# A change to a kernel

A Trainium2 kernel in raw Bass. Each change is traced through the code before it is run; then its result is given, and at the end why.

## The inputs

The reference program's inputs, by name, type and shape:

~~~text
x: float32 [128, 64, 128]
adj: int32 [128, 64, 64]
L0_gnn_W: float32 [128, 128]
L0_gnn_a: float32 [1, 256]
L0_ffn_Wq_pk: float32 [128, 1024]
L0_ffn_pk_keys: float32 [2, 128, 8, 64]
L0_ffn_Wq: float32 [128, 1024]
L0_ffn_keys_table: float32 [131072, 128]
L0_ffn_values_table: float32 [131072, 128]
L0_ffn_Wo: float32 [1024, 128]
L1_gnn_W_msg: float32 [128, 128]
L1_gnn_W_upd: float32 [128, 128]
L1_gnn_bias: float32 [128]
L1_ffn_attention_mask: float32 [8, 1, 1, 2048]
L1_ffn_wr: float32 [128, 1]
L1_ffn_br: float32 [1]
L1_ffn_w1: float32 [128, 512]
L1_ffn_b1: float32 [512]
L1_ffn_w2: float32 [512, 128]
L1_ffn_b2: float32 [128]
~~~

## The kernel

This version passes the check below. Parts that the changes do not touch are left out, as marked.

~~~python
from contextlib import ExitStack
import numpy as np
import concourse.bass as bass
from concourse import mybir
ALU = mybir.AluOpType
ACT = mybir.ActivationFunctionType
AX = mybir.AxisListType
F32 = mybir.dt.float32
U32 = mybir.dt.uint32
U8 = mybir.dt.uint8
I32 = mybir.dt.int32
P = 128
G = 64
D = 128
H = 8
TOPK = 16
NKEY = 128
DK = 64
HID = 512
HC = HID // P
KEPT = 31
SLOTS = 4
ROW_GROUPS = ((0, 5), (5, 11), (11, TOPK))
NG = len(ROW_GROUPS)
SIDE_HEAD = H - 1
SIDE = 5
SIDE_GROUPS = ((SIDE, 9), (9, 13), (13, TOPK))
ROW_BYTES = 2 * D * 4
SP_FETCHES = ([(j, q, q + 32) for j in (0, 1) for q in range(0, P, 32)]
              + [(4, 0, 32), (4, 32, 64), (4, 64, 96), (4, 96, 112)])
ACT_FETCHES = ([(j, q, q + 16) for j in (2, 3) for q in (0, 16)]
               + [(j, q, q + 12) for j in (2, 3) for q in range(32, P, 12)] + [(4, 112, P)])
SP_ROWS = sum(q1 - q0 for _, q0, q1 in SP_FETCHES)
ACT_ROWS = sum(q1 - q0 for _, q0, q1 in ACT_FETCHES)
assert SP_ROWS + ACT_ROWS == SIDE * P
TURNS = H * NG
HALF = HC // 2
QUAD = 4
EPS = 1e-5
NEG_EDGE = -1.0e9
NEG_CAUSAL = -1.0e30
NEG_TAKEN = -3.0e38
GELU_C = 1.5957691216057308
GELU_A = 0.044715
BLOCKS = ((0, 1, 0, 8), (1, 1, 0, 4), (2, 2, 0, 2), (4, 4, 0, 1),
          (0, 1, 8, 8), (1, 1, 4, 4), (2, 2, 2, 3), (4, 4, 1, 2), (8, 8, 0, 1))
CAND = sum(ni * nj for _, ni, _, nj in BLOCKS)
NEAR = sum(ni * nj for _, ni, _, nj in BLOCKS[:4])
PLACE = 2.0 ** 15
class Tile:
    def __init__(self, i, p):
        self.i, self.p, self.n = i, p, i * 2 + p
    def next(self):
        return Tile(self.i, 1) if self.p == 0 else Tile(self.i + 1, 0)
    def prev(self):
        return Tile(self.i, 0) if self.p == 1 else Tile(self.i - 1, 1)
class Steps:
    def __init__(self, eng, sem):
        self.eng, self.sem, self.count = eng, sem, 0
    def mark(self, ins):
        self.count += 1
        ins.then_inc(self.sem, 1)
    def settle(self):
        self.eng.wait_ge(self.sem, self.count)
    def then(self, ins):
        self.mark(ins)
        self.settle()
    def restart(self):
        self.settle()
        self.eng.sem_clear(self.sem)
        self.count = 0
def pool_groups(h):
    return SIDE_GROUPS if h == SIDE_HEAD else ROW_GROUPS
def build(nc, x, adj, gat_wT, gat_a, wq_pk, keysT, wq, table, wo, w_msg, w_upd, bias, wr, br, w1, b1, w2, b2, out):
    TILES = x.shape[0] // P
    ctx = ExitStack()
    with ctx:
        def sb(name, shape, dt=F32):
            return ctx.enter_context(nc.sbuf_tensor(name, shape, dt))
        def bank(name):
            return ctx.enter_context(nc.psum_tensor(name, [P, 4, P], F32))
        def sem(name):
            return ctx.enter_context(nc.semaphore(name))
        def sems(name, n):
            return [sem(f"{name}{i}") for i in range(n)]
        ident = sb("ident", [P, P])
        ident_g = sb("ident_g", [P, G])
        before_g = sb("before_g", [P, G])
        before = sb("before", [P, P])
        causal = sb("causal", [P, P])
        neg_edge = sb("neg_edge", [P, G])
        place_i = sb("place_i", [P, CAND], I32)
        place = sb("place", [P, CAND])
        head_i = sb("head_i", [P, H], I32)
        head_row = sb("head_row", [P, H])
        gat_w_sb = sb("gat_w_sb", [P, D])
        a_cols = sb("a_cols", [P, 2])
        a_left = sb("a_left", [P, P])
        a_right = sb("a_right", [P, P])
        wq_pk_sb = sb("wq_pk_sb", [P, 2 * H * DK])
        keys_sb = sb("keys_sb", [P, H, 2, NKEY])
        wq_sb = sb("wq_sb", [P, H * D])
        wo_sb = sb("wo_sb", [P, H, D])
        w_msg_sb = sb("w_msg_sb", [P, D])
        w_upd_sb = sb("w_upd_sb", [P, D])
        bias_sb = sb("bias_sb", [P, D])
        wr_col = sb("wr_col", [P, 1])
        wr_sb = sb("wr_sb", [P, P])
        br_sb = sb("br_sb", [P, 1])
        w1_sb = sb("w1_sb", [P, HID])
        b1_sb = sb("b1_sb", [P, HC])
        w2_sb = sb("w2_sb", [P, HC, D])
        b2_sb = sb("b2_sb", [P, D])
        x_in = sb("x_in", [P, 2, D])
        adj_in = sb("adj_in", [P, 2, G], I32)
        adj_f = sb("adj_f", [P, 2, P])
        x1 = sb("x1", [P, 2, D])
        qT = sb("qT", [P, 2, H, P])
        row_idx = sb("row_idx", [P, 2, H, TOPK], U32)
        row_w = sb("row_w", [P, 2, H, TOPK])
        out_sb = sb("out_sb", [P, 2, D])
        ln_stats = sb("ln_stats", [P, 4, 6])
        ln_mv = sb("ln_mv", [P, 4, 2])
        ln_ve = sb("ln_ve", [P, 4])
        ln_log = sb("ln_log", [P, 4])
        ln_r0 = sb("ln_r0", [P, 4])
        ln_c = sb("ln_c", [P, 4])
        ln_r = sb("ln_r", [P, 4])
        xn = sb("xn", [P, 4, D])
        xnT = sb("xnT", [P, 4, P])
        gh_sb = sb("gh_sb", [P, D])
        ghT_sb = sb("ghT_sb", [P, P])
        no_edge = sb("no_edge", [P, G], I32)
        edge_raw = sb("edge_raw", [P, G])
        edge = sb("edge", [P, G])
        gat_negmax = sb("gat_negmax", [P, 1])
        gat_sum = sb("gat_sum", [P, 1])
        gat_rsum = sb("gat_rsum", [P, 1])
        gat_p = sb("gat_p", [P, P])
        gat_pT_sb = sb("gat_pT_sb", [P, P])
        qpT = sb("qpT", [P, H, P])
        best = sb("best", [P, 2 * QUAD, 2, TOPK])
        best_u = sb("best_u", [P, QUAD, 2, TOPK], U32)
        left = sb("left", [P, 4, NKEY])
        pair_left = sb("pair_left", [P, QUAD, CAND])
        top_s = sb("top_s", [P, QUAD, TOPK])
        top_u = sb("top_u", [P, QUAD, TOPK], U32)
        top_place = sb("top_place", [P, QUAD, TOPK])
        apart = sb("apart", [P, QUAD, TOPK // 2, CAND])
        row_f = sb("row_f", [P, QUAD, TOPK])
        top_d = sb("top_d", [P, QUAD, TOPK])
        top_e = sb("top_e", [P, QUAD, TOPK])
        top_sum = sb("top_sum", [P, QUAD])
        top_rsum = sb("top_rsum", [P, QUAD])
        rows = sb("rows", [P, SLOTS, TOPK, 2 * D])
        side = sb("side", [P, 2, SIDE, 2 * D])
        side_f = sb("side_f", [P, SIDE])
        side_at = sb("side_at", [SIDE, 2, P], U32)
        table_bytes = table.bitcast(U8).flatten()
        diag = sb("diag", [P, 2, TOPK, P])
        kT_sb = sb("kT_sb", [P, 2, P])
        kv_sb = sb("kv_sb", [P, 4, 2 * D])
        at_sm = sb("at_sm", [P, 2, P])
        at_negmax = sb("at_negmax", [P, 2])
        at_sum = sb("at_sum", [P, 2])
        at_rsum = sb("at_rsum", [P, 2])
        at_p = sb("at_p", [P, 2, P])
        at_pn = sb("at_pn", [P, 2, P])
        at_pT_sb = sb("at_pT_sb", [P, 2, P])
        at_oT_sb = sb("at_oT_sb", [P, H, P])
        x2 = sb("x2", [P, D])
        x3 = sb("x3", [P, D])
        mh_sb = sb("mh_sb", [P, D + 1])
        deg_c = sb("deg_c", [P, 3])
        upd_b = sb("upd_b", [P, D])
        node_sum = sb("node_sum", [P, D])
        wts = sb("wts", [P, G])
        wts_tmp = sb("wts_tmp", [P, G])
        own_w = sb("own_w", [P, 1])
        rank_gt = sb("rank_gt", [P, 1])
        rank_eq = sb("rank_eq", [P, 1])
        rank = sb("rank", [P, 1])
        scale_w = sb("scale_w", [P, 1])
        hid = sb("hid", [P, HC, P])
        hid_q = sb("hid_q", [P, HC, P])
        hid_a = sb("hid_a", [P, HC, P])
        hid_e = sb("hid_e", [P, HC, P])
        hid_g = sb("hid_g", [P, HC, P])
        y_sb = sb("y_sb", [P, D])
        ps_kv = [bank(f"ps_kv{i}") for i in range(2)]
        ps_sim = [bank(f"ps_sim{i}") for i in range(2)]
        ps_at = bank("ps_at")
        ps_c = bank("ps_c")
        ps_hid = bank("ps_hid")
        ps_pair = ctx.enter_context(nc.psum_tensor("ps_pair", [P, 2 * QUAD, G], F32))
        gat_consts_loaded = sem("gat_consts_loaded")
        consts_loaded = sem("consts_loaded")
        consts_made = sem("consts_made")
        consts_spread = sem("consts_spread")
        x_loaded = sems("x_loaded", 2)
        adj_loaded = sems("adj_loaded", 2)
        inputs_used = sem("inputs_used")
        stored = sems("stored", 2)
        var_ready = sems("var_ready", 4)
        rstd_ready = sems("rstd_ready", 4)
        xn_ready = sems("xn_ready", 4)
        xnT_psum = sems("xnT_psum", 4)
        xnT_ready = sems("xnT_ready", 4)
        gat_h = sem("gat_h")
        gat_h_sb = sem("gat_h_sb")
        gat_e = sem("gat_e")
        gat_e_sb = sem("gat_e_sb")
        gat_max = sem("gat_max")
        gat_exp = sem("gat_exp")
        gat_pT = sem("gat_pT")
        gat_pT_done = sem("gat_pT_done")
        gat_o = sem("gat_o")
        q_psum = sem("q_psum")
        q_copied = sem("q_copied")
        sim_ready = sem("sim_ready")
        sim_used = sem("sim_used")
        top_ready = sem("top_ready")
        top_exp = sem("top_exp")
        choice_ready = sem("choice_ready")
        rows_landed = [sems(f"rows_landed{h}_", NG) for h in range(H)]
        side_cols = sem("side_cols")
        side_psum = sem("side_psum")
        side_ready = sem("side_ready")
        sp_landed = sems("sp_landed", 2)
        act_landed = sems("act_landed", 2)
        side_done = sem("side_done")
        side_go = sem("side_go")
        pool_go = sem("pool_go")
        diag_ready = sem("diag_ready")
        kv_done = sem("kv_done")
        kv_copied = sem("kv_copied")
        at_kT = sem("at_kT")
        at_kT_done = sem("at_kT_done")
        at_s = sem("at_s")
        at_max = sem("at_max")
        at_exp = sem("at_exp")
        at_norm = sem("at_norm")
        at_pT = sem("at_pT")
        at_pT_done = sem("at_pT_done")
        at_oT = sem("at_oT")
        at_oT_done = sem("at_oT_done")
        mem_out = sem("mem_out")
        msg_h = sem("msg_h")
        msg_h_sb = sem("msg_h_sb")
        msg_sum = sem("msg_sum")
        ffn_in = sem("ffn_in")
        hid_ready = sem("hid_ready")
        hid_square = sem("hid_square")
        gelu_arg = sem("gelu_arg")
        gelu_exp = sem("gelu_exp")
        gelu_ready = sem("gelu_ready")
        ffn_out = sem("ffn_out")
        out_ready = sem("out_ready")
        vec_steps = sem("vec_steps")
        vec_go = sem("vec_go")
        act_steps = sem("act_steps")
        GAT_CONSTS = [(a_cols[:, :], gat_a), (gat_w_sb[:, :], gat_wT)]
        CONSTS = [
            (wq_pk_sb[:, :], wq_pk), (keys_sb[0:DK, :, 0, :], keysT[0:DK]), (keys_sb[DK:P, :, 1, :], keysT[DK:P]),
            (wq_sb[:, :], wq), (wo_sb[:, :, :], wo.rearrange("(h d) n -> d h n", d=D)),
            (w_msg_sb[:, :], w_msg), (w_upd_sb[:, :], w_upd), (bias_sb[:, :], bias.partition_broadcast(P)),
            (wr_col[:, :], wr), (br_sb[:, :], br.partition_broadcast(P)), (w1_sb[:, :], w1),
            (b1_sb[:, :], b1), (w2_sb[:, :, :], w2.rearrange("(c p) n -> p c n", p=P)),
            (b2_sb[:, :], b2.partition_broadcast(P)),
        ]
        MEMSETS = 10
        POOL_CONSTS = MEMSETS + 3
        SPREAD = 10
        T_NORM0, T_PROJECT, T_EDGES, T_SOFTMAX, T_MIX, T_NORM1, T_QUERIES = 1, 2, 3, 4, 5, 6, 7
        T_WO, T_NORM2, T_MESSAGES, T_SUMS, T_NORM3, T_HIDDEN, T_OUT = 4, 9, 10, 11, 12, 13, 15
        T_SIMS = (8, 9, 11, 13)
        T_MORE_QUERIES = (20, 21)
        T_KEYS = (8, 10, 12, 14)
        T_PAIRS = (12, 16)
        T_SIDE = 20
        T_FETCHES = tuple(range(21))
        def pair_at(prev, t, turn):
            k = turn // 6 - 1
            return (t, k, turn % 6) if k >= 0 else (prev, H // 2 - 1, turn % 6)
        block = ctx.enter_context(nc.Block())
        def addresses(kind, t, j, q0, q1):
            _, picks = nc.values_load_multi_w_load_instructions(
                side_at[j:j + 1, t.p, q0:q1], engines=(kind,), min_val=0, max_val=(H * NKEY * NKEY - 1) * ROW_BYTES,
                skip_runtime_bounds_check_because="it is made of two keys' numbers and a head's")
            return picks
        def fetch(queue, t, j, q, at):
            return queue.dma_start(side[q:q + 1, t.p, j, :].bitcast(U8), table_bytes[bass.ds(at, ROW_BYTES)].unsqueeze(0))
        @block.sync
        def _(sp):
            def load(t):
                sp.dma_start(x_in[:, t.p, :], x[bass.ds(t.n * P, P), :]).then_inc(x_loaded[t.p], 16)
                sp.dma_start(adj_in[:, t.p, :], adj[bass.ds(t.n * P, P), :]).then_inc(adj_loaded[t.p], 16)
            def side_rows(t):
                sp.wait_ge(side_ready, t.n + 1)
                sp.wait_ge(side_done, t.n + 1)
                sp.sem_inc(side_go, 1)
                for j, q0, q1 in SP_FETCHES:
                    picks = addresses(mybir.EngineType.SP, t, j, q0, q1)
                    for q in range(q0, q1):
                        fetch(sp, t, j, q, picks[q - q0]).then_inc(sp_landed[t.p], 16)
            def load_after(t):
                sp.wait_ge(inputs_used, t.n + 1)
                load(Tile(t.i + 1, t.p))
            def store(t):
                sp.wait_ge(out_ready, t.n + 1)
                sp.dma_start(out[bass.ds(t.n * P, P), :], out_sb[:, t.p, :]).then_inc(stored[t.p], 16)
            sp.sem_inc(stored[0], 16)
            sp.sem_inc(stored[1], 16)
            load(Tile(0, 0))
            for dst, src in GAT_CONSTS:
                sp.dma_start(dst, src).then_inc(gat_consts_loaded, 16)
            sp.wait_ge(consts_made, 1)
            for dst, src in CONSTS:
                sp.dma_start(dst, src).then_inc(consts_loaded, 16)
            load(Tile(0, 1))
            load_after(Tile(0, 0))
            side_rows(Tile(0, 0))
            load_after(Tile(0, 1))
            side_rows(Tile(0, 1))
            with sp.Fori(0, TILES // 2 - 2) as i:
                load_after(Tile(i + 1, 0))
                store(Tile(i, 0))
                side_rows(Tile(i + 1, 0))
                load_after(Tile(i + 1, 1))
                store(Tile(i, 1))
                side_rows(Tile(i + 1, 1))
            for p in range(2):
                store(Tile(TILES // 2 - 2, p))
                side_rows(Tile(TILES // 2 - 1, p))
            for p in range(2):
                store(Tile(TILES // 2 - 1, p))
            for p in range(2):
                sp.wait_ge(stored[p], 16 * (TILES // 2 + 1))
        @block.gpsimd
        def _(pool):
            pool.memset(keys_sb[:, :, :, :], 0.0).then_inc(consts_made, 1)
            pool.memset(ident[:, :], 0.0).then_inc(consts_made, 1)
            pool.memset(causal[:, :], 0.0).then_inc(consts_made, 1)
            pool.memset(before[:, :], 1.0).then_inc(consts_made, 1)
            pool.memset(neg_edge[:, :], NEG_EDGE).then_inc(consts_made, 1)
            pool.memset(adj_f[:, :, :], 0.0).then_inc(consts_made, 1)
            pool.memset(gat_p[:, :], 0.0).then_inc(consts_made, 1)
            pool.memset(mh_sb[:, D:D + 1], 1.0).then_inc(consts_made, 1)
            pool.iota(place_i[:, :], [[1, CAND]], base=0, channel_multiplier=0).then_inc(consts_made, 1)
            pool.iota(head_i[:, :], [[1, H]], base=0, channel_multiplier=0).then_inc(consts_made, 1)
            pool.wait_ge(consts_made, MEMSETS)
            pool.affine_select(out=ident[:, :], in_=ident[:, :], compare_op=ALU.not_equal, fill=1.0, base=0,
                               pattern=[[-1, P]], channel_multiplier=1).then_inc(consts_made, 1)
            pool.affine_select(out=before[:, :], in_=before[:, :], compare_op=ALU.is_gt, fill=0.0, base=0,
                               pattern=[[-1, P]], channel_multiplier=1).then_inc(consts_made, 1)
            pool.affine_select(out=causal[:, :], in_=causal[:, :], compare_op=ALU.is_ge, fill=NEG_CAUSAL, base=0,
                               pattern=[[-1, P]], channel_multiplier=1).then_inc(consts_made, 1)
            def gathers(t):
                for h in range(H):
                    slot = h % SLOTS
                    if h % QUAD == 0:
                        pool.wait_ge(choice_ready, t.n * 2 + h // QUAD + 1)
                    pool.wait_ge(kv_done, t.n * H + h + 1)
                    pool.sem_inc(pool_go, 1)
                    for group, (j0, j1) in enumerate(pool_groups(h)):
                        for j in range(j0, j1):
                            pool.indirect_dma_start(
                                out=rows[:, slot, j, :], out_offset=None, in_=table,
                                in_offset=bass.IndirectOffsetOnAxis(ap=row_idx[:, t.p, h, j:j + 1], axis=0),
                            ).then_inc(rows_landed[h][group], 16)
            with pool.Fori(0, TILES // 2) as i:
                gathers(Tile(i, 0))
                gathers(Tile(i, 1))
        @block.vector
        def _(dve):
            own = Steps(dve, vec_steps)
            mark, then, settle = own.mark, own.then, own.settle
            V = nc.vector
            def norm_stats(t, j, src):
                then(V.bn_stats(ln_stats[:, j, :], src))
                then(V.bn_aggr(ln_mv[:, j, :], ln_stats[:, j, :]))
                V.tensor_scalar(ln_ve[:, j:j + 1], ln_mv[:, j, 1:2], EPS, None, ALU.add).then_inc(var_ready[j], 1)
            def norm_apply(t, j, src):
                ve, r0, c, r = (b[:, j:j + 1] for b in (ln_ve, ln_r0, ln_c, ln_r))
                dve.wait_ge(rstd_ready[j], t.n + 1)
                then(V.scalar_tensor_tensor(c, r0, r0, ve, ALU.mult, ALU.mult))
                then(V.tensor_scalar(c, c, -0.5, 1.5, ALU.mult, ALU.add))
                then(V.tensor_tensor(r, r0, c, ALU.mult))
                V.tensor_scalar(xn[:, j, :], src, ln_mv[:, j, 0:1], r, ALU.subtract, ALU.mult).then_inc(xn_ready[j], 1)
            def scores_max(t, k):
                dve.wait_ge(at_s, t.n * 4 + k + 1)
                then(V.tensor_tensor(at_sm[:, :, :], ps_at[:, 2:4, :],
                                     causal[:, :].unsqueeze(1).to_broadcast([P, 2, P]), ALU.add))
                V.tensor_reduce(at_negmax[:, :], at_sm[:, :, :], AX.X, ALU.max, negate=True).then_inc(at_max, 1)
            def scores_norm(t, k):
                dve.wait_ge(at_exp, t.n * 4 + k + 1)
                then(V.reciprocal(at_rsum[:, :], at_sum[:, :]))
                V.tensor_tensor(at_pn[:, :, :], at_p[:, :, :],
                                at_rsum[:, :].unsqueeze(2).to_broadcast([P, 2, P]), ALU.mult).then_inc(at_norm, 1)
            def f_norm0(t):
                dve.wait_ge(x_loaded[t.p], (t.i + 1) * 16)
                norm_stats(t, 0, x_in[:, t.p, :])
                norm_apply(t, 0, x_in[:, t.p, :])
            def f_edges(t):
                dve.wait_ge(adj_loaded[t.p], (t.i + 1) * 16)
                mark(V.tensor_scalar(no_edge[:, :], adj_in[:, t.p, :], 0.0, None, ALU.is_equal))
                dve.wait_ge(gat_e_sb, t.n + 1)
                then(V.scalar_tensor_tensor(edge[:, :], edge_raw[:, :], 0.2, edge_raw[:, :], ALU.mult, ALU.max))
                then(V.copy_predicated(edge[:, :], no_edge[:, :], neg_edge[:, :]))
                V.tensor_reduce(gat_negmax[:, :], edge[:, :], AX.X, ALU.max, negate=True).then_inc(gat_max, 1)
            def f_sum(t):
                dve.wait_ge(gat_exp, t.n + 1)
                mark(V.reciprocal(gat_rsum[:, :], gat_sum[:, :]))
            def f_residual(t):
                dve.wait_ge(gat_o, t.n + 1)
                settle()
                then(V.scalar_tensor_tensor(x1[:, t.p, :], ps_c[:, 1, :], gat_rsum[:, :], x_in[:, t.p, :],
                                            ALU.mult, ALU.add))
                norm_stats(t, 1, x1[:, t.p, :])
                norm_apply(t, 1, x1[:, t.p, :])
            def f_adjacency(t):
                for g in range(2):
                    r = slice(g * G, (g + 1) * G)
                    mark(V.tensor_copy(adj_f[r, t.p, r], adj_in[r, t.p, :]))
                settle()
                dve.sem_inc(inputs_used, 1)
            def keys_first(t, q):
                dve.wait_ge(sim_ready, t.n * 4 + q + 1)
                dve.sem_inc(vec_go, 1)
                for c in range(4):
                    e, side = 2 * (q % 2) + c % 2, c // 2
                    mark(V.max(best[:, e, side, 0:8], ps_sim[q % 2][:, c, :]))
                settle()
                for c in range(4):
                    e, side = 2 * (q % 2) + c % 2, c // 2
                    mark(V.match_replace(left[:, c, :], best[:, e, side, 0:8], ps_sim[q % 2][:, c, :], NEG_TAKEN))
            def keys_rest(t, q):
                for c in range(4):
                    e, side = 2 * (q % 2) + c % 2, c // 2
                    ins = V.max_index(best_u[:, e, side, 0:8], best[:, e, side, 0:8], ps_sim[q % 2][:, c, :])
                    if c < 3:
                        mark(ins)
                    else:
                        ins.then_inc(sim_used, 1)
                settle()
                for c in range(4):
                    e, side = 2 * (q % 2) + c % 2, c // 2
                    mark(V.max(best[:, e, side, 8:16], left[:, c, :]))
                settle()
                for c in range(4):
                    e, side = 2 * (q % 2) + c % 2, c // 2
                    mark(V.max_index(best_u[:, e, side, 8:16], best[:, e, side, 8:16], left[:, c, :]))
            def pair_scores(t, d):
                settle()
                dve.wait_ge(sim_used, t.n * 4 + 2 * d + 2)
                mark(V.tensor_copy(best[:, QUAD:2 * QUAD, 0, :], best_u[:, :, 0, :]))
                then(V.tensor_scalar(best[:, QUAD:2 * QUAD, 1, :], best_u[:, :, 1, :], float(NKEY), None, ALU.mult))
                at = 0
                for i0, ni, j0, nj in BLOCKS:
                    a = best[:, :, 0, i0:i0 + ni].unsqueeze(3).to_broadcast([P, 2 * QUAD, ni, nj])
                    b = best[:, :, 1, j0:j0 + nj].unsqueeze(2).to_broadcast([P, 2 * QUAD, ni, nj])
                    o = ps_pair[:, :, at:at + ni * nj].rearrange("p e (i j) -> p e i j", i=ni)
                    mark(V.tensor_tensor(o, a, b, ALU.add))
                    at += ni * nj
                settle()
                mark(V.tensor_tensor(ps_pair[:, QUAD:2 * QUAD, 0:CAND], ps_pair[:, QUAD:2 * QUAD, 0:CAND],
                                     place[:, :].unsqueeze(1).to_broadcast([P, QUAD, CAND]), ALU.add))
            def pairs_first(t, d):
                for e in range(QUAD):
                    mark(V.max(top_s[:, e, 0:8], ps_pair[:, e, 0:CAND]))
                settle()
                for e in range(QUAD):
                    mark(V.match_replace(pair_left[:, e, :], top_s[:, e, 0:8], ps_pair[:, e, 0:CAND], NEG_TAKEN))
                for e in range(QUAD):
                    mark(V.max_index(top_u[:, e, 0:8], top_s[:, e, 0:8], ps_pair[:, e, 0:CAND]))
                settle()
            def pairs_rest(t, d):
                for e in range(QUAD):
                    mark(V.max(top_s[:, e, 8:16], pair_left[:, e, :]))
                settle()
                for e in range(QUAD):
                    mark(V.max_index(top_u[:, e, 8:16], top_s[:, e, 8:16], pair_left[:, e, :]))
                V.tensor_tensor(top_d[:, :, :], top_s[:, :, :], top_s[:, :, 0:1].to_broadcast([P, QUAD, TOPK]),
                                ALU.subtract).then_inc(top_ready, 1)
                settle()
                then(V.tensor_scalar(top_place[:, :, :], top_u[:, :, :], PLACE, None, ALU.mult))
            def pair_rows(t, d, half):
                ks = slice(half * 8, half * 8 + 8)
                n = (NEAR, CAND)[half]
                settle()
                then(V.tensor_tensor(
                    apart[:, :, :, 0:n], ps_pair[:, QUAD:2 * QUAD, 0:n].unsqueeze(2).to_broadcast([P, QUAD, 8, n]),
                    top_place[:, :, ks].unsqueeze(3).to_broadcast([P, QUAD, 8, n]), ALU.subtract))
                mark(V.tensor_reduce(row_f[:, :, ks], apart[:, :, :, 0:n], AX.X, ALU.min, apply_absolute_value=True))
            def pair_weights(t, d):
                hs = slice(QUAD * d, QUAD * (d + 1))
                settle()
                mark(V.tensor_tensor(row_idx[:, t.p, hs, :], row_f[:, :, :],
                                     head_row[:, hs].unsqueeze(2).to_broadcast([P, QUAD, TOPK]), ALU.add))
                if SIDE_HEAD // QUAD == d:
                    V.tensor_scalar(side_f[:, :], row_f[:, SIDE_HEAD % QUAD, 0:SIDE],
                                    float(SIDE_HEAD * NKEY * NKEY), None, ALU.add).then_inc(side_cols, 1)
                dve.wait_ge(top_exp, t.n * 2 + d + 1)
                then(V.tensor_reduce(top_sum[:, :], top_e[:, :, :], AX.X, ALU.add))
                then(V.reciprocal(top_rsum[:, :], top_sum[:, :]))
                V.tensor_tensor(row_w[:, t.p, hs, :], top_e[:, :, :],
                                top_rsum[:, :].unsqueeze(2).to_broadcast([P, QUAD, TOPK]),
                                ALU.mult).then_inc(choice_ready, 1)
            def side_addresses(t):
                dve.wait_ge(side_psum, t.n + 1)
                V.tensor_scalar(side_at[:, t.p, :], ps_hid[0:SIDE, 0, :], float(ROW_BYTES), None,
                                ALU.mult).then_inc(side_ready, 1)
            def t_residual(t):
                dve.wait_ge(mem_out, t.n + 1)
                then(V.tensor_tensor(x2[:, :], ps_hid[:, 0, :], x1[:, t.p, :], ALU.add))
                norm_stats(t, 2, x2[:, :])
                norm_apply(t, 2, x2[:, :])
            def t_sums(t):
                dve.wait_ge(msg_sum, t.n + 1)
                deg = ps_c[:, 0, 0:1]
                mark(V.tensor_scalar(deg_c[:, 0:1], deg, 1.0, None, ALU.max))
                mark(V.tensor_scalar(deg_c[:, 1:2], deg, 0.0, None, ALU.is_gt))
                mark(V.tensor_tensor(upd_b[:, :], ps_c[:, 2, :], bias_sb[:, :], ALU.add))
                settle()
                then(V.reciprocal(deg_c[:, 2:3], deg_c[:, 0:1]))
                then(V.tensor_tensor(deg_c[:, 0:1], deg_c[:, 1:2], deg_c[:, 2:3], ALU.mult))
                then(V.scalar_tensor_tensor(node_sum[:, :], ps_c[:, 3, :], deg_c[:, 0:1], upd_b[:, :],
                                            ALU.mult, ALU.add))
                then(V.scalar_tensor_tensor(x3[:, :], node_sum[:, :], 0.0, x2[:, :], ALU.max, ALU.add))
                norm_stats(t, 3, x3[:, :])
                norm_apply(t, 3, x3[:, :])
            def t_hidden(t):
                dve.wait_ge(ffn_in, t.n + 1)
                for half in range(2):
                    cs = slice(half * HALF, (half + 1) * HALF)
                    V.tensor_tensor(hid[:, cs, :], ps_hid[:, cs, :],
                                    b1_sb[:, cs].unsqueeze(2).to_broadcast([P, HALF, P]), ALU.add).then_inc(hid_ready, 1)
                for g in range(2):
                    r = slice(g * G, (g + 1) * G)
                    mark(V.tensor_scalar(wts[r, :], ps_c[r, 1, r], br_sb[r, :], None, ALU.add))
            def t_gelu_arg(t):
                for half in range(2):
                    cs = slice(half * HALF, (half + 1) * HALF)
                    dve.wait_ge(hid_square, t.n * 2 + half + 1)
                    then(V.tensor_tensor(hid_a[:, cs, :], hid_q[:, cs, :], hid[:, cs, :], ALU.mult))
                    V.tensor_scalar(hid_a[:, cs, :], hid_a[:, cs, :], -50.0, -GELU_C, ALU.max,
                                    ALU.mult).then_inc(gelu_arg, 1)
                then(V.scalar_tensor_tensor(wts_tmp[:, :], wts[:, :], 1.0, ident_g[:, :], ALU.mult, ALU.mult,
                                            accum_out=own_w[:, :]))
                then(V.tensor_scalar(wts_tmp[:, :], wts[:, :], own_w[:, :], None, ALU.is_gt, ALU.add,
                                     accum_out=rank_gt[:, :]))
                then(V.scalar_tensor_tensor(wts_tmp[:, :], wts[:, :], own_w[:, :], before_g[:, :], ALU.is_equal,
                                            ALU.mult, accum_out=rank_eq[:, :]))
                then(V.tensor_tensor(rank[:, :], rank_gt[:, :], rank_eq[:, :], ALU.add))
                mark(V.scalar_tensor_tensor(scale_w[:, :], rank[:, :], KEPT - 0.5, own_w[:, :], ALU.is_lt, ALU.mult))
            def t_gelu(t):
                for half in range(2):
                    cs = slice(half * HALF, (half + 1) * HALF)
                    dve.wait_ge(gelu_exp, t.n * 2 + half + 1)
                    then(V.reciprocal(hid_e[:, cs, :], hid_e[:, cs, :]))
                    V.tensor_tensor(hid_g[:, cs, :], hid[:, cs, :], hid_e[:, cs, :], ALU.mult).then_inc(gelu_ready, 1)
            def t_out(t):
                dve.wait_ge(ffn_out, t.n + 1)
                then(V.tensor_tensor(y_sb[:, :], ps_c[:, 2, :], b2_sb[:, :], ALU.add))
                then(V.scalar_tensor_tensor(y_sb[:, :], y_sb[:, :], scale_w[:, :], xn[:, 3, :], ALU.mult, ALU.add))
                dve.wait_ge(stored[t.p], (t.i + 1) * 16)
                V.tensor_tensor(out_sb[:, t.p, :], y_sb[:, :], x3[:, :], ALU.add).then_inc(out_ready, 1)
            def step(prev, t, nxt):
                for turn in range(TURNS):
                    of, k, part = pair_at(prev, t, turn)
                    if of and part == 1:
                        scores_max(of, k)
                        scores_norm(of, k)
                    if nxt:
                        if turn == T_NORM0 - 1: f_norm0(nxt)
                        if turn == T_EDGES: f_edges(nxt)
                        if turn == T_SOFTMAX: f_sum(nxt)
                        if turn == T_MIX: f_residual(nxt)
                    if prev:
                        if turn == T_WO: t_residual(prev)
                        if turn == T_SUMS: t_sums(prev)
                        if turn == T_HIDDEN: t_hidden(prev)
                        if turn == T_HIDDEN + 1:
                            t_gelu_arg(prev)
                            t_gelu(prev)
                        if turn == T_OUT: t_out(prev)
                    if nxt:
                        if turn == T_SUMS: f_adjacency(nxt)
                        for d in range(2):
                            if turn == T_PAIRS[d]: pair_scores(nxt, d)
                            if turn == T_PAIRS[d] + 1: pairs_first(nxt, d)
                            if turn == T_PAIRS[d] + 2:
                                pairs_rest(nxt, d)
                                pair_rows(nxt, d, 0)
                            if turn == T_PAIRS[d] + 3:
                                pair_rows(nxt, d, 1)
                                pair_weights(nxt, d)
                        if turn == T_SIDE: side_addresses(nxt)
                        for q in range(4):
                            if turn == T_KEYS[q]: keys_first(nxt, q)
                            if turn == T_KEYS[q] + 1: keys_rest(nxt, q)
                own.restart()
            def begin(t):
                f_norm0(t)
                f_edges(t)
                f_sum(t)
                f_residual(t)
                f_adjacency(t)
                dve.wait_ge(consts_loaded, 16 * len(CONSTS))
                V.tensor_copy(wr_sb[:, :], wr_col[:, 0:1].to_broadcast([P, P])).then_inc(consts_spread, 1)
                dve.wait_ge(consts_spread, SPREAD)
                for d in range(2):
# ... lines 613 to 623 left out
            def end(t):
                scores_max(t, H // 2 - 1)
                scores_norm(t, H // 2 - 1)
                t_residual(t)
                t_sums(t)
                t_hidden(t)
                t_gelu_arg(t)
                t_gelu(t)
                t_out(t)
            dve.wait_ge(consts_made, POOL_CONSTS)
            dve.wait_ge(gat_consts_loaded, 16 * len(GAT_CONSTS))
            V.tensor_copy(a_left[:, :], a_cols[:, 0:1].to_broadcast([P, P])).then_inc(consts_spread, 1)
            V.tensor_copy(a_right[:, :], a_cols[:, 1:2].to_broadcast([P, P])).then_inc(consts_spread, 1)
            V.tensor_scalar(place[:, :], place_i[:, :], PLACE, None, ALU.mult).then_inc(consts_spread, 1)
            V.tensor_scalar(head_row[:, :], head_i[:, :], float(NKEY * NKEY), None, ALU.mult).then_inc(consts_spread, 1)
            for g in range(2):
                r = slice(g * G, (g + 1) * G)
# ... lines 641 to 644 left out
            begin(first)
            step(None, first, first.next())
            with dve.Fori(0, TILES // 2 - 1) as i:
                step(Tile(i, 0), Tile(i, 1), Tile(i + 1, 0))
                step(Tile(i, 1), Tile(i + 1, 0), Tile(i + 1, 1))
            step(last.prev(), last, None)
            end(last)
        @block.scalar
        def _(act):
            own = Steps(act, act_steps)
            A = nc.scalar
            def rstd(t, j):
                act.wait_ge(var_ready[j], t.n + 1)
                own.then(A.activation(ln_log[:, j:j + 1], ln_ve[:, j:j + 1], ACT.Ln))
                A.activation(ln_r0[:, j:j + 1], ln_log[:, j:j + 1], ACT.Exp, scale=-0.5).then_inc(rstd_ready[j], 1)
            def copy_xnT(t, j):
                act.wait_ge(xnT_psum[j], t.n + 1)
                A.copy(xnT[:, j, :], ps_c[:, 0, :]).then_inc(xnT_ready[j], 1)
            def diagonals(t, h, group, between=None):
                j0, j1 = ROW_GROUPS[group]
                q = q1 = 0
                if between:
# ... lines 667 to 673 left out
                if group == 0 and h % QUAD == 0:
                    act.wait_ge(choice_ready, t.n * 2 + h // QUAD + 1)
                for j in range(j0, j1):
                    ins = A.activation(diag[:, h % 2, j, :], ident[:, :], ACT.Copy, scale=row_w[:, t.p, h, j:j + 1])
                    if j1 == TOPK and j == j1 - 1:
                        ins.then_inc(diag_ready, 1)
                    upto = q1 if j == j1 - 1 else min(q1, q + 2)
                    for q in range(q, upto):
                        fetch(act, tf, jf, q, picks[q - q0]).then_inc(act_landed[tf.p], 16)
                    q = upto
            def copy_kv(t, h):
                act.wait_ge(kv_done, t.n * H + h + 1 + SLOTS)
                A.copy(kv_sb[:, h % 4, :], ps_kv[h % 2][:, 0:2, :].rearrange("p a b -> p (a b)")).then_inc(kv_copied, 1)
            def copy_kT(t, k):
                act.wait_ge(at_kT, t.n * 4 + k + 1)
                A.copy(kT_sb[:, :, :], ps_at[:, 0:2, :]).then_inc(at_kT_done, 1)
            def scores_exp(t, k):
                act.wait_ge(at_max, t.n * 4 + k + 1)
                for b in range(2):
                    ins = A.activation(at_p[:, b, :], at_sm[:, b, :], ACT.Exp, bias=at_negmax[:, b:b + 1],
                                       accum_out=at_sum[:, b:b + 1])
                ins.then_inc(at_exp, 1)
            def copy_pT(t, k):
                act.wait_ge(at_pT, t.n * 4 + k + 1)
                A.copy(at_pT_sb[:, :, :], ps_at[:, 0:2, :]).then_inc(at_pT_done, 1)
            def copy_oT(t, k):
                act.wait_ge(at_oT, t.n * 4 + k + 1)
                A.copy(at_oT_sb[:, 2 * k:2 * k + 2, :], ps_at[:, 2:4, :]).then_inc(at_oT_done, 1)
            def f_copies(t):
                act.wait_ge(gat_h, t.n + 1)
                own.mark(A.copy(ghT_sb[:, :], ps_c[:, 2, :]))
                A.copy(gh_sb[:, :], ps_c[:, 1, :]).then_inc(gat_h_sb, 1)
            def f_edges(t):
                act.wait_ge(gat_e, t.n + 1)
                for g in range(2):
                    r = slice(g * G, (g + 1) * G)
                    ins = A.copy(edge_raw[r, :], ps_c[r, 3, r])
                ins.then_inc(gat_e_sb, 1)
                act.wait_ge(gat_max, t.n + 1)
                for g in range(2):
                    r = slice(g * G, (g + 1) * G)
                    ins = A.activation(gat_p[r, r], edge[r, :], ACT.Exp, bias=gat_negmax[r, :],
                                       accum_out=gat_sum[r, :])
                ins.then_inc(gat_exp, 1)
            def f_softmax(t):
                act.wait_ge(gat_pT, t.n + 1)
                A.copy(gat_pT_sb[:, :], ps_c[:, 0, :]).then_inc(gat_pT_done, 1)
            def f_queries(t, part, u):
                act.wait_ge(q_psum, t.n * 4 + part + 1)
                if part < 2:
                    dst, s = qpT[:, 4 * part:4 * part + 4, :], 1.0
                else:
                    dst, s = qT[:, t.p, 4 * (part - 2):4 * (part - 2) + 4, :], float(D) ** -0.5
                A.mul(dst, ps_sim[part % 2][:, :, :], s).then_inc(q_copied, 1)
            def top_exps(t, d):
                act.wait_ge(top_ready, t.n * 2 + d + 1)
                A.activation(top_e[:, :, :], top_d[:, :, :], ACT.Exp).then_inc(top_exp, 1)
            def t_messages(t):
                act.wait_ge(msg_h, t.n + 1)
                A.copy(mh_sb[:, 0:D], ps_c[:, 1, :]).then_inc(msg_h_sb, 1)
            def t_square(t, half):
                act.wait_ge(hid_ready, t.n * 2 + half + 1)
                cs = slice(half * HALF, (half + 1) * HALF)
                own.then(A.activation(hid_q[:, cs, :], hid[:, cs, :], ACT.Square))
                A.activation(hid_q[:, cs, :], hid_q[:, cs, :], ACT.Copy, bias=1.0, scale=GELU_A).then_inc(hid_square, 1)
            def t_exp(t, half):
                act.wait_ge(gelu_arg, t.n * 2 + half + 1)
                cs = slice(half * HALF, (half + 1) * HALF)
                own.then(A.activation(hid_e[:, cs, :], hid_a[:, cs, :], ACT.Exp))
                A.activation(hid_e[:, cs, :], hid_e[:, cs, :], ACT.Copy, bias=1.0).then_inc(gelu_exp, 1)
            def step(prev, t, nxt):
                for turn in range(TURNS):
                    h, group = divmod(turn, NG)
                    if h + 1 < H:
                        diagonals(t, h + 1, group, (t, T_FETCHES.index(turn)) if turn in T_FETCHES else None)
                    elif nxt:
                        diagonals(nxt, 0, group)
# ... lines 751 to 822 left out
            begin(first)
            step(None, first, first.next())
            with act.Fori(0, TILES // 2 - 1) as i:
                step(Tile(i, 0), Tile(i, 1), Tile(i + 1, 0))
                step(Tile(i, 1), Tile(i + 1, 0), Tile(i + 1, 1))
            step(last.prev(), last, None)
            end(last)
        @block.tensor
        def _(pe):
            T = nc.tensor
            def mm(out, lhsT, rhs, start=True, stop=True):
                return T.matmul(out, lhsT, rhs, start=start, stop=stop)
            def turn_xn(t, j):
                pe.wait_ge(xn_ready[j], t.n + 1)
                T.transpose(ps_c[:, 0, :], xn[:, j, :], ident[:, :]).then_inc(xnT_psum[j], 1)
            def weigh(t, h, group):
                slot, b = h % SLOTS, h % 2
                j0, j1 = pool_groups(h)[group]
                first, last = pool_groups(h)[0][0], TOPK - 1
                if group == 0:
                    pe.wait_ge(diag_ready, t.n * H + h + 1)
                    pe.wait_ge(kv_copied, t.n * H + h + 1)
                pe.wait_ge(rows_landed[h][group], (t.n + 1) * (16 * (j1 - j0)))
                acc = ps_kv[b][:, 0:2, :].rearrange("p a b -> p (a b)")
                if j1 == TOPK and h == SIDE_HEAD:
                    pe.wait_ge(sp_landed[t.p], (t.i + 1) * (16 * SP_ROWS))
                    pe.wait_ge(act_landed[t.p], (t.i + 1) * (16 * ACT_ROWS))
                    for j in range(SIDE):
                        ins = mm(acc, diag[:, b, j, :], side[:, t.p, j, :], start=False, stop=False)
                    ins.then_inc(side_done, 1)
                for j in range(j0, j1):
                    ins = mm(acc, diag[:, b, j, :], rows[:, slot, j, :], start=j == first, stop=j == last)
                if j1 == TOPK:
                    ins.then_inc(kv_done, 1)
            def turn_k(t, k, first=False):
                pe.wait_ge(kv_copied, t.n * H + 2 * k + 2 + 2)
                if not first:
                    pe.wait_ge(at_oT_done, t.n * 4 + k)
                for b in range(2):
                    ins = T.transpose(ps_at[:, b, :], kv_sb[:, (2 * k + b) % 4, 0:D], ident[:, :])
                ins.then_inc(at_kT, 1)
            def scores(t, k):
                pe.wait_ge(q_copied, t.n * 4 + 4)
                pe.wait_ge(at_kT_done, t.n * 4 + k + 1)
                for b in range(2):
                    ins = mm(ps_at[:, 2 + b, :], qT[:, t.p, 2 * k + b, :], kT_sb[:, b, :])
                ins.then_inc(at_s, 1)
            def turn_p(t, k):
                pe.wait_ge(at_norm, t.n * 4 + k + 1)
                for b in range(2):
                    ins = T.transpose(ps_at[:, b, :], at_pn[:, b, :], ident[:, :])
                ins.then_inc(at_pT, 1)
            def attend(t, k):
                pe.wait_ge(at_pT_done, t.n * 4 + k + 1)
                for b in range(2):
                    ins = mm(ps_at[:, 2 + b, :], kv_sb[:, (2 * k + b) % 4, D:2 * D], at_pT_sb[:, b, :])
                ins.then_inc(at_oT, 1)
            def f_project(t):
                pe.wait_ge(xnT_ready[0], t.n + 1)
                mm(ps_c[:, 1, :], xnT[:, 0, :], gat_w_sb[:, :])
                mm(ps_c[:, 2, :], gat_w_sb[:, :], xnT[:, 0, :]).then_inc(gat_h, 1)
            def f_edges(t):
                pe.wait_ge(gat_h_sb, t.n + 1)
                mm(ps_c[:, 3, :], ghT_sb[:, :], a_left[:, :], stop=False)
                mm(ps_c[:, 3, :], a_right[:, :], ghT_sb[:, :], start=False).then_inc(gat_e, 1)
            def f_softmax(t):
                pe.wait_ge(gat_exp, t.n + 1)
                T.transpose(ps_c[:, 0, :], gat_p[:, :], ident[:, :]).then_inc(gat_pT, 1)
            def f_mix(t):
                pe.wait_ge(gat_pT_done, t.n + 1)
                mm(ps_c[:, 1, :], gat_pT_sb[:, :], gh_sb[:, :]).then_inc(gat_o, 1)
            def f_queries(t, part, first=False):
                if part < 2:
                    pe.wait_ge(xnT_ready[1], t.n + 1)
                    if not first:
                        pe.wait_ge(q_copied, t.n * 4 - 1 + part)
                else:
                    pe.wait_ge(sim_used, t.n * 4 + part + 1)
                w = wq_pk_sb if part < 2 else wq_sb
                for c in range(4):
                    n = 4 * (part % 2) + c
                    ins = mm(ps_sim[part % 2][:, c, :], w[:, n * P:(n + 1) * P], xnT[:, 1, :])
                ins.then_inc(q_psum, 1)
            def similarities(t, q):
                if q < 2:
                    pe.wait_ge(q_copied, t.n * 4 + 2)
                else:
                    pe.wait_ge(sim_used, t.n * 4 + q - 1)
                for side in range(2):
                    chunk = 4 * side + q
                    ins = mm(ps_sim[q % 2][:, 2 * side:2 * side + 2, :].rearrange("p a b -> p (a b)"),
                             qpT[:, chunk, :], keys_sb[:, chunk, :, :].rearrange("p a b -> p (a b)"))
                ins.then_inc(sim_ready, 1)
            def turn_side(t):
                pe.wait_ge(side_cols, t.n + 1)
                T.transpose(ps_hid[0:SIDE, 0, :], side_f[:, :], ident[:, :]).then_inc(side_psum, 1)
            def t_wo(t, behind):
                pe.wait_ge(at_oT_done, t.n * 4 + 4)
                pe.wait_ge(side_ready, t.n + 1 + behind)
                for h in range(H):
                    ins = mm(ps_hid[:, 0, :], at_oT_sb[:, h, :], wo_sb[:, h, :], start=h == 0, stop=h == H - 1)
                ins.then_inc(mem_out, 1)
            def t_messages(t):
                pe.wait_ge(xnT_ready[2], t.n + 1)
                mm(ps_c[:, 2, :], xnT[:, 2, :], w_upd_sb[:, :])
                mm(ps_c[:, 1, :], xnT[:, 2, :], w_msg_sb[:, :]).then_inc(msg_h, 1)
            def t_sums(t):
                pe.wait_ge(msg_h_sb, t.n + 1)
                mm(ps_c[:, 3, :], adj_f[:, t.p, :], mh_sb[:, 0:D])
                mm(ps_c[:, 0, 0:1], adj_f[:, t.p, :], mh_sb[:, D:D + 1]).then_inc(msg_sum, 1)
            def t_hidden(t):
                pe.wait_ge(xnT_ready[3], t.n + 1)
                mm(ps_c[:, 1, :], wr_sb[:, :], xnT[:, 3, :])
                for c in range(HC):
                    ins = mm(ps_hid[:, c, :], w1_sb[:, c * P:(c + 1) * P], xnT[:, 3, :])
                ins.then_inc(ffn_in, 1)
            def t_out(t):
                for c in range(HC):
                    if c % HALF == 0:
                        pe.wait_ge(gelu_ready, t.n * 2 + c // HALF + 1)
                    ins = mm(ps_c[:, 2, :], hid_g[:, c, :], w2_sb[:, c, :], start=c == 0, stop=c == HC - 1)
                ins.then_inc(ffn_out, 1)
            def step(prev, t, nxt):
                for turn in range(TURNS):
# ... lines 947 to 949 left out
                    if of:
                        if part == 0: turn_k(of, k, first=prev is None and k == 0)
                        if part == 1: scores(of, k)
                        if part == 2: turn_p(of, k)
# ... lines 954 to 994 left out
            def end(t):
                turn_k(t, H // 2 - 1)
                scores(t, H // 2 - 1)
                turn_p(t, H // 2 - 1)
                attend(t, H // 2 - 1)
                t_wo(t, 0)
                turn_xn(t, 2)
                t_messages(t)
                t_sums(t)
                turn_xn(t, 3)
                t_hidden(t)
                t_out(t)
# ... lines 1007 to 1013 left out
            begin(first)
            step(None, first, first.next())
            with pe.Fori(0, TILES // 2 - 1) as i:
                step(Tile(i, 0), Tile(i, 1), Tile(i + 1, 0))
                step(Tile(i, 1), Tile(i + 1, 0), Tile(i + 1, 1))
            step(last.prev(), last, None)
            end(last)
def layout(x, adj, L0_gnn_W, L0_gnn_a, L0_ffn_Wq_pk, L0_ffn_pk_keys, L0_ffn_Wq, L0_ffn_keys_table,
# ... lines 1022 to 1024 left out
    keys = np.asarray(L0_ffn_pk_keys)
    keys = keys.transpose(2, 3, 0, 1).reshape(4, 2, DK, 2, NKEY)
    keys = keys.transpose(1, 2, 3, 0, 4).reshape(P, H, NKEY)
    return {
        "x": c(np.asarray(x).reshape(-1, D)), "adj": c(np.asarray(adj).reshape(-1, G)),
# ... lines 1030 to 1036 left out
def kernel(**inputs):
# ... lines 1038 to 1044 left out
    args = [nc.dram_tensor(k, a.shape, mybir.dt.from_np(a.dtype), kind="ExternalInput").ap()
            for k, a in arrays.items()]
    out = nc.dram_tensor("out_dram", (shape[0] * shape[1], shape[2]), F32, kind="ExternalOutput").ap()
# ... lines 1048 to 1051 left out
~~~

## The check

Each version is built for the chip and then run in the instruction-level simulator with its race detector on. The run must end, and the outputs must be finite and agree with the reference within bounds. A version can fail by a data race, a semaphore race, a deadlock, NaN or inf, wrong values, a read of memory that it has not written, or a refusal by the build. The simulator fills memory that was never written with NaN and refuses most reads of bytes that still belong to an earlier tile.

## Change 1, to the kernel above

~~~diff
--- before.py
+++ after.py
@@ -454,11 +454,15 @@
                 settle()
                 dve.wait_ge(sim_used, t.n * 4 + 2 * d + 2)
                 mark(V.tensor_copy(best[:, QUAD:2 * QUAD, 0, :], best_u[:, :, 0, :]))
-                then(V.tensor_scalar(best[:, QUAD:2 * QUAD, 1, :], best_u[:, :, 1, :], float(NKEY), None, ALU.mult))
+                near = ps_pair[:, :, CAND:CAND + 8]
+                mark(V.tensor_copy(near[:, 0:QUAD, :], best[:, 0:QUAD, 1, 0:8]))
+                mark(V.tensor_scalar(near[:, QUAD:2 * QUAD, :], best_u[:, :, 1, 0:8], float(NKEY), None, ALU.mult))
+                then(V.tensor_scalar(best[:, QUAD:2 * QUAD, 1, 8:16], best_u[:, :, 1, 8:16], float(NKEY), None,
+                                     ALU.mult))
                 at = 0
                 for i0, ni, j0, nj in BLOCKS:
                     a = best[:, :, 0, i0:i0 + ni].unsqueeze(3).to_broadcast([P, 2 * QUAD, ni, nj])
-                    b = best[:, :, 1, j0:j0 + nj].unsqueeze(2).to_broadcast([P, 2 * QUAD, ni, nj])
+                    b = (near[:, :, j0:j0 + nj] if j0 < 8 else best[:, :, 1, j0:j0 + nj]).unsqueeze(2).to_broadcast([P, 2 * QUAD, ni, nj])
                     o = ps_pair[:, :, at:at + ni * nj].rearrange("p e (i j) -> p e i j", i=ni)
                     mark(V.tensor_tensor(o, a, b, ALU.add))
                     at += ni * nj
~~~

### Trace

1. The diff has one hunk, in `pair_scores`.
 - New name `near = ps_pair[:, :, CAND:CAND + 8]`, a view of PSUM.
 - `near[:, 0:QUAD, :]` is filled from `best[:, 0:QUAD, 1, 0:8]`; `near[:, QUAD:2 * QUAD, :]` from `best_u[:, :, 1, 0:8]` times 128.
 - The old write of `best[:, QUAD:2 * QUAD, 1, :]` shrinks to columns 8:16, still under `then`.
 - Operand `b` becomes `near` for `j0 < 8` and stays `best` otherwise. Semaphore `vec_steps` gains two increments per call.

2. Does `near` fit? CAND is 8+4+4+4+8+4+6+8+8 = 54. `ps_pair` is [P, 8, 64] F32, which is 2048 bytes per partition, one bank. `near` covers columns 54 to 61 of each 64, inside the row. The outputs use `at` = 0, 8, 12, 16, 20, 28, 32, 38, 46 and end at 54. No output column overlaps `near`.

3. Do the slices of `b` stay within 8 columns? For `j0 < 8` the ends are 8, 4, 2, 1, then 4+4 = 8, 2+3 = 5, 1+2 = 3, and 0+1 = 1. The one block with `j0 == 8` reads `best[:, :, 1, 8:16]`. `near[:, :, j0:j0+nj]` is [P, 8, nj]; with `unsqueeze(2)` it broadcasts to [P, 8, ni, nj], the shape of `a` and `o`, with the same number of dimensions as before.

4. Are the new operands legal? The vector engine may take at most one tensor input from PSUM. In the block adds `a` is SBUF and `b` is PSUM, so there is one. The Trainium skill's PSUM page asks for 4-byte write dtypes; `ps_pair` is F32, so both fills and the adds comply. A uint32 source with an fp32 result was already used in the removed `tensor_scalar`. The final add of `place` has `ps_pair` and SBUF `place`, again one PSUM input.

5. Is `near` written and complete before it is read? The sequence is mark (`best` copy), mark (`near` 0:4), mark (`near` 4:8), then (`best` 8:16). `then` calls `settle`, which waits for `self.count`, and that includes all four increments. The reads follow in the BLOCKS loop. With a count of N on entry, the wait is for N+4, and all four must have finished. This closes the same-engine read-after-write, which program order alone would not.

6. Are the sources of the fills ready? `best[:, 0:4, 1, 0:8]` comes from marked `V.max` calls in `keys_first`, covered by the opening `settle()`. `best_u[..., 0:8]` comes from `keys_rest`: three marked, the c = 3 one on `sim_used`. For t.n = 0, d = 0 the wait is for 2, meaning q = 0 and 1; for d = 1 it is 4. Entries e = 0..3 are all covered by two q with two heads each, on both sides.

7. Could overwriting `near` hit an outstanding read? Reads of `near` happen only in the block adds, and the `settle()` before the `place` add waits for them. The next call, d = 1 at turn 16, opens with another `settle()`. Before that, `pairs_first` and `pair_rows` read only columns 0:CAND or 0:NEAR, so the selection never sees the eight extra columns.

8. Does anything still need `best[:, 4:8, 1, 0:8]`, which is no longer written? Key steps use e up to 3; `a` reads side 0; `b` reads side 1 only at 8:16. No printed reader remains, so no unwritten NaN is taken up.

9. Can a block add writing `ps_pair` collide with the next one reading `near` in the same bank? The bytes are disjoint (0..53 against 54..61), and the PSUM page makes the collision one between two engines. Every printed access to `ps_pair` is by the vector engine; the tensor and scalar blocks use `ps_hid`, `ps_c`, `ps_sim`, `ps_at` and `ps_kv`.

10. Do the two additional increments disturb a count? `Steps` counts them in Python as they are emitted, and `restart` settles and clears at the end of each step. No other engine waits on `vec_steps` in the printed lines. Callers inside `begin` are left out; the function is self-contained, so they receive the same order.

11. Are the values the same? Entries 0:4 are an exact fp32 copy; 4:8 are index times 128, at most 16256. The sums keep their operands and order.

12. Nothing found fails. The riskiest access is the block add reading `near` from PSUM just after it is filled, closed by `then(...)` on the last preparation instruction. A pass is forecast.

Verdict before the run: it passes the check (chance of passing: 91 in 100).

### Result

The version passed the check.

## Why change 1 passed

A near version failed with a data race:

~~~text
PsumBankConflict: PSUM bank conflict (core 0): DVE WRITE(ps_kv0) and the earlier Activation READ(ps_kv0) both use PSUM bank 0, partitions 0-31, and nothing orders them: the earlier instruction is Activation instruction #229 and engine DVE is only synchronized with Activation instructions through #228.
Prior Instruction I-9883 : ACT TensorCopy wait:S[kv_done]>=7 out=[dt.float32@kv_sb_set+512:[[1024, 128], [1, 256]]] in=[dt.float32@ps_kv0_set:[[512, 128], [1, 256]]]  update:S[kv_copied]++1
Current Instruction I-8119 : DVE TensorCopy out=[dt.float32@ps_kv0_set+256:[[512, 128], [1, 64]]] in=[dt.float32@best_set+16:[[256, 128], [32, 4], [1, 16]]]  update:S[vec_steps]++1
~~~

From that version to this one:

~~~diff
--- before.py
+++ after.py
@@ -193,5 +193,4 @@
         ps_c = bank("ps_c")
         ps_hid = bank("ps_hid")
-        second = ps_kv[0][:, 2, :].rearrange("p (e k) -> p e k", k=TOPK)
         ps_pair = ctx.enter_context(nc.psum_tensor("ps_pair", [P, 2 * QUAD, G], F32))
         gat_consts_loaded = sem("gat_consts_loaded")
@@ -456,10 +455,13 @@
                 dve.wait_ge(sim_used, t.n * 4 + 2 * d + 2)
                 mark(V.tensor_copy(best[:, QUAD:2 * QUAD, 0, :], best_u[:, :, 0, :]))
-                mark(V.tensor_copy(second[:, 0:QUAD, :], best[:, 0:QUAD, 1, :]))
-                then(V.tensor_scalar(second[:, QUAD:2 * QUAD, :], best_u[:, :, 1, :], float(NKEY), None, ALU.mult))
+                near = ps_pair[:, :, CAND:CAND + 8]
+                mark(V.tensor_copy(near[:, 0:QUAD, :], best[:, 0:QUAD, 1, 0:8]))
+                mark(V.tensor_scalar(near[:, QUAD:2 * QUAD, :], best_u[:, :, 1, 0:8], float(NKEY), None, ALU.mult))
+                then(V.tensor_scalar(best[:, QUAD:2 * QUAD, 1, 8:16], best_u[:, :, 1, 8:16], float(NKEY), None,
+                                     ALU.mult))
                 at = 0
                 for i0, ni, j0, nj in BLOCKS:
                     a = best[:, :, 0, i0:i0 + ni].unsqueeze(3).to_broadcast([P, 2 * QUAD, ni, nj])
-                    b = second[:, :, j0:j0 + nj].unsqueeze(2).to_broadcast([P, 2 * QUAD, ni, nj])
+                    b = (near[:, :, j0:j0 + nj] if j0 < 8 else best[:, :, 1, j0:j0 + nj]).unsqueeze(2).to_broadcast([P, 2 * QUAD, ni, nj])
                     o = ps_pair[:, :, at:at + ni * nj].rearrange("p e (i j) -> p e i j", i=ni)
                     mark(V.tensor_tensor(o, a, b, ALU.add))
~~~

The weak place is the PSUM home of `near`. It is a view, `ps_pair[:, :, CAND:CAND + 8]`. CAND is 54, so it takes columns 54 to 61 of each 64, and the block adds write only columns 0 to 53. `ps_pair` fills one 2 KiB bank (8 × 64 × 4 bytes), and every printed access to it is by the vector engine. The fills are ordered before the adds by `then(...)`, which waits for all four marked increments. Each block add has at most one PSUM input: `b` is in PSUM for `j0 < 8` and in SBUF for the block with `j0 == 8`, and `a` is always in SBUF.

The near version shows what that choice of bank prevents. Its `second` was `ps_kv[0][:, 2, :]`, from column 256 of `ps_kv0`. The scalar engine's `copy_kv` reads columns 0 to 255 of the same bank: the message names that read (`wait:S[kv_done]>=7`) and the DVE TensorCopy writing `ps_kv0_set+256`, with nothing ordering them. The bytes are disjoint. The deciding rule, in the message and on the Trainium skill's PSUM page, is that two engines must be ordered per bank and quadrant, not per address. `pair_scores` waits on `sim_used` and its own steps, neither of which follows `copy_kv`. The skill page says such an overlap raises an error on the chip; no chip run is shown.

The trace in hindsight. The forecast was right. Step 9 decided it: `ps_pair` is used only by the vector engine, while other engines use `ps_kv` and the other banks. Steps 2, 3 and 5 recount correctly: CAND 54, output offsets ending at 54, slices ending at 8 or less, and a wait for N+4. Step 8 is also sound, since the only later read of side 1 in `best` entries 4:8 is columns 8:16, which are written. Step 4 overstates one point: it says `b` is PSUM in the block adds, but in the block with `j0 == 8` it is `best`, in SBUF, as step 3 says. The limit of one PSUM input holds either way. The callers in `begin` are left out, as step 10 said; the passing run settles that they build and run in the simulator. The maximum of 16256 in step 11 is 127 × 128.

To carry over. When scratch data moves into spare PSUM columns, list every engine that touches that whole bank, and check that an order exists with each one even where the columns are disjoint. Then check that the fills are waited for before the same engine reads them.
